# A change to a kernel

A Trainium2 kernel in raw Bass. Each change is traced through the code before it is run; then its result is given, and at the end why.

## The inputs

The reference program's inputs, by name, type and shape:

~~~text
x: float32 [100000, 128]
src: int32 [25000]
dst: int32 [25000]
edge_attr_128: float32 [25000, 128]
L0_gnn_W: float32 [128, 128]
L0_gnn_att_src: float32 [4, 32]
L0_gnn_att_dst: float32 [4, 32]
L0_gnn_bias: float32 [128]
L0_gnn_gamma: float32 [128]
L0_gnn_beta: float32 [128]
L1_gnn_Wq: float32 [3, 128, 128]
L1_gnn_bq: float32 [3, 128]
L1_gnn_Wn: float32 [3, 128, 128]
L1_gnn_bn: float32 [3, 128]
L1_gnn_We: float32 [3, 128, 128]
L1_gnn_be: float32 [3, 128]
L1_gnn_attn: float32 [3, 128]
~~~

## The kernel

This version passes the check below. Parts that the changes do not touch are left out, as marked.

~~~python
from contextlib import ExitStack
import numpy as np
import concourse.bass as bass
from concourse import mybir
P = 128
D = 128
N = 100000
E = 25000
HEADS = 4
HOPS = 3
TILE_GROUP = 4
CHUNK = TILE_GROUP * P
CHUNKS = 2 * -(-E // (2 * CHUNK))
E_PAD = CHUNKS * CHUNK
TILES = E_PAD // P
HALVES = 2
LINES = TILES // HALVES
ROWS = 8
# ... lines 19 to 22 left out
X_RING = 6
EPS = 1e-5
# ... lines 25 to 30 stand in the diff
    turns = (total - first) // ring
    with eng.Fori(0, turns) as j:
        for u in range(first, first + ring):
            visit(j * ring + u, u % ring, j + u // ring)
    for n in range(first + turns * ring, total):
        visit(n, n % ring, n // ring)
# ... lines 37 to 40 left out
def build(nc, x, src_tiles, dst_tiles, next_tiles, edge_ids, dst_lines, prev_lines, next_lines, edge_attr,
# ... lines 42 to 49 left out
    with ctx:
        def sb(name, shape, dt=f32):
            return ctx.enter_context(nc.sbuf_tensor(name, shape, dt))
# ... lines 53 to 66 left out
        h_chunks = [chunked(h_tables[0][0:E_PAD, :])] + [chunked(t[0:E_PAD, :]) for t in h_tables[1:]]
# ... lines 68 to 74 stand in the diff
        w_att = sb("w_att", [P, 4 * HEADS])
        wq_sb = sb("wq_sb", [P, HOPS, D])
        wn_sb = sb("wn_sb", [P, HOPS, D])
        we_sb = sb("we_sb", [P, HOPS, D])
# ... lines 79 to 82 left out
        attn_sb = sb("attn_sb", [P, HOPS])
# ... lines 84 to 103 left out
        last_t = sb("last_t", [P, TILES])
# ... lines 105 to 109 left out
        V = sb("V", [P, E_PAD])
        scores = sb("scores", [P, TILES, 2 * HEADS])
        coef = sb("coef", [P, TILES, 4 * HEADS])
# ... lines 113 to 116 left out
        ring_a = [ring_all[:, r] for r in range(X_RING)]
        ring_b = [sb(f"ring_b{r}", [P, TILE_GROUP, D]) for r in range(3)]
# ... lines 119 to 122 left out
        aT = sb("aT", [P, CHUNK])
        bT = sb("bT", [P, CHUNK])
        hd_pair = sb("hd_pair", [P, 2, CHUNK])
        hd_out = [hd_pair[:, r, :] for r in range(2)]
        y_sb = [sb(f"y_sb{r}", [P, TILE_GROUP, D]) for r in range(2)]
# ... lines 128 to 138 stand in the diff
        t_sb, z_sb = tz_pair[:, 0, :], tz_pair[:, 1, :]
        own_sb = [tz_pair[:, r, :] for r in range(2)]
        STATS = 3 * TILE_GROUP
        stats = sb("stats", [P, STATS, 6])
        mean = sb("mean", [P, STATS])
        gap = sb("gap", [P, STATS])
# ... lines 145 to 150 stand in the diff
        def lines_in(pair):
# ... lines 152 to 168 left out
        bank = [ctx.enter_context(nc.psum_tensor(f"bank{i}", [P, 512], f32)) for i in range(8)]
        def tile_of(b, t):
            return bank[b][:, t * P:(t + 1) * P]
# ... lines 172 to 184 left out
        staged = sem("staged")
        pool_seen, sync_seen, vector_seen = sem("pool_seen"), sem("sync_seen"), sem("vector_seen")
        pos_put, pos_got = sems("pos_put", 2), sems("pos_got", 2)
        pos_copied, pos_ready, hop1_ready = sem("pos_copied"), sem("pos_ready"), sem("hop1_ready")
        step = sem("step")
# ... lines 190 to 192 left out
        nn_y, nn_gelu, nn_out = sem("nn_y"), sem("nn_gelu"), sem("nn_out")
        nn_stored = sems("nn_stored", NODE_RING)
        xs_in, xd_in = sems("xs_in", X_RING), sems("xd_in", 3)
        l_sq, l_read, l_p = sem("l_sq"), sem("l_read"), sem("l_p")
        l_norm, l_T, l_relu, l_h = sem("l_norm"), sem("l_T"), sem("l_relu"), sem("l_h")
        l_hd, l_y, l_gelu, l_n, l_own = sem("l_hd"), sem("l_y"), sem("l_gelu"), sem("l_n"), sem("l_own")
        xd_stored, hd_stored, own_stored = sems("xd_stored", 3), sems("hd_stored", 2), sems("own_stored", 2)
        gx_in, gh_in = sems("gx_in", X_RING), sems("gh_in", 2)
        g_sq, g_read = sem("g_sq"), sem("g_read")
        g_staged, g_cT, g_cTs, g_bc, g_o = sem("g_staged"), sem("g_cT"), sem("g_cTs"), sem("g_bc"), sem("g_o")
        g_u, g_y, g_gelu, g_x1, g_n = sem("g_u"), sem("g_y"), sem("g_gelu"), sem("g_x1"), sem("g_n")
        g_h, g_hT, g_hTs, g_q, g_done = sem("g_h"), sem("g_hT"), sem("g_hTs"), sem("g_q"), sem("g_done")
        x1_stored, h1_stored = sems("x1_stored", 2), sems("h1_stored", 2)
        hs_in, ea_in = sems("hs_in", 2), sems("ea_in", 2)
        h_staged, h_T, h_Ts, h_v, h_q = sem("h_staged"), sem("h_T"), sem("h_Ts"), sem("h_v"), sem("h_q")
        h_vs, h_z, h_sc, h_scs = sem("h_vs"), sem("h_z"), sem("h_sc"), sem("h_scs")
        k_staged, k_bc, k_h, k_T, k_done = sem("k_staged"), sem("k_bc"), sem("k_h"), sem("k_T"), sem("k_done")
        k_stored, x1_in, put_done = sems("k_stored", 2), sems("x1_in", 2), sems("put_done", 2)
# ... lines 211 to 216 stand in the diff
        @block.sync
        def _(sp):
# ... lines 219 to 222 left out
            for dst, src in ((bias_bc, bias), (gamma_bc, gamma), (beta_bc, beta)):
                sp.dma_start(dst[:], src.to_broadcast([P, D])).then_inc(loaded, 16)
# ... lines 225 to 227 left out
            part = D // HEADS
# ... lines 229 to 354 left out
        def _(pool):
            def wait_count(s, value):
                pool.wait_ge(s, value)
                pool.sem_inc(pool_seen, 1)
            def stage(dst, cols_of):
                nc.gpsimd.tensor_copy(dst[:], cols_of).then_inc(staged, 1)
# ... lines 361 to 403 left out
            pool.sem_inc(pos_ready, 1)
            def get_x(n, slot, use):
# ... lines 406 to 408 left out
                pool.wait_ge(staged, 2)
                gather(lambda t: ring_a[slot][:, t, :], x, idx_a[trio], xs_in[slot])
                gather(lambda t: ring_b[trio][:, t, :], x, idx_b[trio], xd_in[trio])
                pool.sem_clear(staged)
            def get_x_again(n, slot, use):
# ... lines 414 to 416 left out
                wait_count(l_n, n - X_RING + 1)
# ... lines 418 to 422 left out
                get_x(n, n, 0)
# ... lines 424 to 430 stand in the diff
            stage_coef(0, 0)
            stage_coef(1, 1)
            visits(pool, 2, CHUNKS, 2, stage_coef_again)
            for hop in range(HOPS):
                base, uses = hop * CHUNKS, hop * CHUNKS // 2
# ... lines 436 to 445 left out
                def get_h(n, slot, use):
                    c = CHUNKS - 1 - n
                    nc.gpsimd.tensor_copy(coef_st[slot][:, :, 0], cols(inner_t, c)).then_inc(h_staged, 1)
# ... lines 449 to 458 left out
                pool.wait_ge(p2["done"], hop + 2)
                def stage_hop_coef(n, slot):
                    nc.gpsimd.tensor_copy(coef_st[slot][:, :, 0:3],
                                          coef[:, bass.ts(n, TILE_GROUP), 0:3]).then_inc(k_staged, 1)
                def stage_hop_coef_again(n, slot, use):
                    wait_count(k_bc, base + n - 1)
                    stage_hop_coef(n, slot)
# ... lines 466 to 472 left out
                def put_out(n, slot):
                    stage(idx_a[slot], cols(put_i, n))
                    pool.wait_ge(staged, 1)
                    wait_count(k_done, base + n + 1)
                    scatter(out, idx_a[slot], lambda t: h_sb[slot][:, t, :], put_done[slot])
# ... lines 478 to 497 stand in the diff
                return last
            def node_relu(n):
                act.wait_ge(nn_T, n + 1)
                nc.scalar.activation(aT[:], bank[0][:, :], ACT.Relu).then_inc(nn_relu, 1)
                nc.scalar.activation(bT[:], bank[1][:, :], ACT.Relu).then_inc(nn_relu, 1)
# ... lines 503 to 505 left out
            def node_gelu(n, slot):
                act.wait_ge(nn_y, n + 1)
                nc.scalar.activation(node_y[slot], node_y[slot], ACT.Gelu).then_inc(nn_gelu, 1)
# ... lines 509 to 522 left out
            def l_relu_x(n, par):
                act.wait_ge(l_T, n + 1)
                nc.scalar.activation(relus[par][0][:], bank[0][:, :], ACT.Relu)
                nc.scalar.activation(relus[par][1][:], bank[1][:, :], ACT.Relu).then_inc(l_relu, 1)
            def l_values(n, pair, pair_use):
                act.wait_ge(l_h, n + 1)
                act.wait_ge(hd_stored[pair], 16 * (pair_use + 1))
                copy(V[:, bass.ts(n, CHUNK)], bank[2][:, :])
                copy(hd_out[pair], bank[3][:, :]).then_inc(l_hd, 1)
# ... lines 532 to 538 left out
            def l_gelu_of(n, pair):
                act.wait_ge(l_y, n + 1)
# ... lines 541 to 554 stand in the diff
            for n in range(3):
                l_turn(n, n, 0, n)
# ... lines 557 to 563 left out
            def softmax_exps(run, heads):
                K = heads * HALVES
# ... lines 566 to 568 left out
                nc.scalar.activation(PL[:, 0:K], PL[:, 0:K], ACT.Exp).then_inc(p2["exp"], 1)
                if run == 0:
                    act.wait_ge(p2["args2"], 1)
                    nc.scalar.activation(C1[:, 0:K], C1[:, 0:K], ACT.Exp)
                    nc.scalar.activation(C2[:, 0:K], C2[:, 0:K], ACT.Exp).then_inc(p2["exp2"], 1)
# ... lines 574 to 580 stand in the diff
                           par).then_inc(g_sq, 1)
            def g_gelu_of(n, pair):
                act.wait_ge(g_y, n + 1)
# ... lines 584 to 590 stand in the diff
                act.wait_ge(g_q, n + 1)
# ... lines 592 to 601 stand in the diff
            g_coef(0)
# ... lines 603 to 613 left out
            g_rows(CHUNKS - 1, 1)
# ... lines 615 to 624 stand in the diff
                                         bias=v_bias[:, hop:hop + 1]).then_inc(h_vs, 1)
                def h_scores(n):
# ... lines 627 to 643 stand in the diff
                    k_out(0, 0)
# ... lines 645 to 647 left out
        def _(dve):
            steps = [0]
            def land(ins, meanwhile=None):
                steps[0] += 1
                at = steps[0]
                ins.then_inc(step, 1)
                if meanwhile is not None:
                    meanwhile()
                dve.wait_ge(step, at)
            def signal(ins, s):
                land(ins)
                dve.sem_inc(s, 1)
            def settle():
# ... lines 661 to 667 stand in the diff
                def chain(ins):
                    land(ins, lambda: between(at[0]))
# ... lines 670 to 686 left out
                chain(v.tensor_scalar(r.bitcast(i32), r.bitcast(i32), -1.0, RSQRT_SEED, ALU.mult, ALU.add))
                for _ in range(3):
# ... lines 689 to 696 stand in the diff
                land(last)
            def normalize(first, tiles, done):
                for i, (dst, src) in enumerate(tiles):
                    k = first + i
                    last = v.tensor_scalar(dst, src, mean[:, k:k + 1], rstd[:, k:k + 1], ALU.subtract, ALU.mult)
                signal(last, done)
# ... lines 703 to 714 left out
            land(v.memset(bias_ones[:], 0.0))
# ... lines 716 to 721 stand in the diff
            land(v.tensor_scalar(row_mean[:], row_mean[:], 1.0 / D, None, ALU.mult))
            land(v.tensor_scalar(w_mid[:], w_sb[:], row_mean[:, 0:1], None, ALU.subtract))
            land(v.tensor_scalar(bias_bc[:], bias_bc[:], row_mean[:, 1:2], None, ALU.subtract))
            for row in (0, 32, 64):
                part = bias_rows[row:row + 1, :, :]
# ... lines 727 to 754 left out
            dve.sem_inc(weights_ready, 1)
            dve.wait_ge(zeroed, 32)
            settle()
            def node_sum(n, slot):
                dve.wait_ge(nn_gelu, n + 1)
# ... lines 760 to 762 left out
                scale_shift(node_y[slot], node_tiles(slot % 2), first_r, nn_read, nn_y)
# ... lines 764 to 781 stand in the diff
                if earlier >= 1:
# ... lines 783 to 802 left out
            settle()
# ... lines 804 to 824 stand in the diff
                        v.bn_stats(stats[:, t, :], (tiles_of(ring_a[ahead]) + tiles_of(ring_b[ahead % 3]))[t])
                if later:
                    ahead_use = use + (1 if slot == X_RING - 1 else 0)
                    dve.wait_ge(xs_in[ahead], 64 * (ahead_use + 1))
                    dve.wait_ge(xd_in[ahead % 3], 64 * (of_three(ahead, ahead_use)[1] + 1))
                if earlier >= 2:
                    dve.wait_ge(l_sq, n - 1)
                norms = 3 * G if earlier >= 3 else 2 * G
                inverse_std(norms, squares[:, pair, 0:G] if earlier >= 2 else None, between=between)
                if earlier >= 1:
                    dve.wait_ge(l_T, n)
                sources = tiles_of(ring_a[slot]) + tiles_of(ring_b[slot % 3])
                normalize(0, [(xn[:, t, :], src) for t, src in enumerate(sources)], l_norm)
                if earlier >= 2:
                    l_scale(n - 2, pair, norms)
                if earlier >= 3:
                    l_apply_x1(n - 3, 1 - pair, pair_use - (2 if pair == 0 else 1))
                settle()
            dve.wait_ge(xs_in[0], 64)
# ... lines 844 to 852 stand in the diff
                l_x1(m - 3, (m - 3) % X_RING)
# ... lines 854 to 866 left out
            dve.sem_inc(hop1_ready, 1)
            def softmax(run, heads):
                K = heads * HALVES
# ... lines 870 to 939 left out
                    signal(v.tensor_tensor(C2, C2, DL[:], ALU.mult), p2["coef"])
                else:
                    land(v.reciprocal(DL[:, 0:K], DL[:, 0:K]))
                    signal(v.tensor_tensor(by_head(C1), by_head(DL), lines_bc(last_l), ALU.mult), p2["coef"])
# ... lines 944 to 954 left out
            def g_sum_part(i, n, pair, first=False):
                if i == 0:
                    v.tensor_tensor(pv[:], bank[2][:, :], V[:, bass.ts(n, CHUNK)], ALU.mult)
                elif i == 1:
                    v.tensor_tensor(own_sb[pair], bank[4][:, :], hd_out[pair], ALU.mult)
                elif i == 2:
                    start = 0.0 if first else run_sum[1 - pair][:, CHUNK - 1:CHUNK]
                    v.tensor_tensor_scan(run_sum[pair][:], bank[1][:, :], pv[:], start, ALU.mult, ALU.add)
                elif i == 4:
                    v.tensor_tensor(o_sb[pair], bank[3][:, :], run_sum[pair][:], ALU.mult).then_inc(g_o, 1)
            def g_sum_waits(n, pair, pair_use):
# ... lines 966 to 992 stand in the diff
                g_sum_part(i, 0, 0, first=True)
                land(v.memset(var_e[:, 0:1], 0.0))
            dve.wait_ge(g_sq, 1)
            g_sum_waits(1, 1, 0)
# ... lines 997 to 1012 stand in the diff
                def h_query(n, slot, first=False):
# ... lines 1014 to 1020 stand in the diff
                    dve.wait_ge(h_vs, base + n + 1)
                    dve.sem_inc(vector_seen, 1)
                    land(v.scalar_tensor_tensor(out=t_sb[:], in0=run_sum[slot][:], scalar=bq_sb[:, hop:hop + 1],
                                                in1=V[:, bass.ts(CHUNKS - 1 - n, CHUNK)], op0=ALU.add, op1=ALU.add))
                    signal(v.scalar_tensor_tensor(out=z_sb[:], in0=t_sb[:], scalar=SLOPE, in1=t_sb[:],
                                           op0=ALU.mult, op1=ALU.max), h_z)
                def h_turn(n, slot, use):
                    h_query(n, slot)
                    h_leaky(n - 1, 1 - slot)
                    settle()
                h_query(0, 0, first=True)
                settle()
                visits(dve, 1, CHUNKS, 2, h_turn)
                dve.wait_ge(h_sc, base + CHUNKS - 1)
# ... lines 1035 to 1047 stand in the diff
                    signal(v.tensor_tensor(h_sb[slot][:], rows_of(3), x1_sb[slot][:], ALU.add), k_done)
                def k_turn(n, slot, use):
                    k_sum(n, slot)
                    if hop == HOPS - 1:
                        s, u = prev(slot, use)
# ... lines 1053 to 1070 stand in the diff
                return nc.tensor.matmul(dst, lhsT, rhs, start=start, stop=stop)
            def tr(dst, src):
                k = src.shape[0]
                return nc.tensor.transpose(dst, src, ident[0:k, 0:k])
            pe.wait_ge(loaded, 16 * LOADS - 16)
            pe.wait_ge(att_loaded, 16 * 2 * HEADS)
            tr(tile_of(0, 0), w_sb[:]).then_inc(wT_done, 1)
            pe.wait_ge(wT_copied, 1)
            mm(bank[1][:, 0:2 * HEADS], wT[:], att_sb[:]).then_inc(watt_done, 1)
# ... lines 1080 to 1130 left out
            def softmax(run, heads):
# ... lines 1132 to 1158 left out
                pe.wait_ge(p2["coef"], run + 1)
# ... lines 1160 to 1163 left out
                pe.wait_ge(p2["done"], run + 1)
            pe.wait_ge(l_hd, CHUNKS)
            pe.wait_ge(l_n, CHUNKS)
            softmax(0, HEADS)
# ... lines 1168 to 1180 stand in the diff
                    pe.wait_ge(g_read, n)
# ... lines 1182 to 1188 left out
            def g_turned(n, slot):
                pe.wait_ge(g_h, n + 1)
# ... lines 1191 to 1193 left out
            def g_query(n):
                pe.wait_ge(g_hTs, n + 1)
                mm(bank[7][:, :], wq_sb[:, 0, :], aT[:]).then_inc(g_q, 1)
            def g_turn(n, slot, use, earlier=3):
                g_bcast(n + 1, 1 - slot)
                if earlier >= 4:
                    pe.wait_ge(g_done, n - 3)
                if earlier >= 3:
                    g_query(n - 3)
                g_project(n, slot, first=earlier == 0)
                if earlier >= 2:
                    g_turned(n - 2, slot)
# ... lines 1206 to 1217 left out
            for hop in range(HOPS):
                base, uses = hop * CHUNKS, hop * CHUNKS // 2
                if hop:
# ... lines 1221 to 1250 stand in the diff
                softmax(hop + 1, 1)
# ... lines 1252 to 1261 stand in the diff
                    if not first:
                        pe.wait_ge(k_done, base + n)
# ... lines 1264 to 1276 stand in the diff
_SHAPES = ["x", "src_tiles", "dst_tiles", "next_tiles", "edge_ids", "dst_lines", "prev_lines", "next_lines",
           "edge_attr", "W", "att", "bias", "gamma", "beta", "Wq", "Wn", "We", "bq", "bn", "be", "attn",
           "ident", "sel"]
def kernel(**inputs):
# ... lines 1281 to 1284 left out
    given = {k: _np.asarray(v) for k, v in inputs.items()}
# ... lines 1286 to 1289 left out
    def lines(a):
        return a.reshape(HALVES, LINES, P).transpose(1, 0, 2)
# ... lines 1292 to 1301 stand in the diff
        "dst_lines": lines(dst), "prev_lines": lines(before), "next_lines": lines(after),
        "edge_attr": given["edge_attr_128"], "W": given["L0_gnn_W"],
        "att": _np.stack([given["L0_gnn_att_src"], given["L0_gnn_att_dst"]]),
# ... lines 1305 to 1311 stand in the diff
    for name in _SHAPES:
        a = _np.ascontiguousarray(data[name])
# ... lines 1314 to 1318 left out
~~~

## The check

Each version is built for the chip and then run in the instruction-level simulator with its race detector on. The run must end, and the outputs must be finite and agree with the reference within bounds. A version can fail by a data race, a semaphore race, a deadlock, NaN or inf, wrong values, a read of memory that it has not written, or a refusal by the build. The simulator fills memory that was never written with NaN and refuses most reads of bytes that still belong to an earlier tile.

## Change 1, to the kernel above

~~~diff
--- before.py
+++ after.py
@@ -25,6 +25,7 @@
 NONE = -1e30
 SKIP = 1 << 20
 SLOPE = 0.2
+PARTS = 3
 RSQRT_SEED = float(0x5F3759DF)
 assert (N - (BLOCKS - 1) * BLOCK) % ROWS == 0
 def visits(eng, first, total, ring, visit):
@@ -68,7 +69,9 @@
         own_chunks = chunked(h_tables[0][E_PAD:2 * E_PAD, :])
         hd_chunks = hd_feat.rearrange("f (c e) -> c f e", e=CHUNK)
         ident = sb("ident", [P, P])
-        sel = sb("sel", [4 * HEADS, 4, P])
+        sel = sb("sel", [PARTS * 4 * HEADS, 4, P])
+        sel_bf = sb("sel_bf", [PARTS * 4 * HEADS, 4, P], bf16)
+        ident_bf = sb("ident_bf", [P, P], bf16)
         w_sb = sb("w_sb", [P, D])
         wT = sb("wT", [P, D])
         att_sb = sb("att_sb", [P, 2 * HEADS])
@@ -128,11 +131,15 @@
         x1_sb = [sb(f"x1_sb{r}", [P, TILE_GROUP, D]) for r in range(2)]
         h_sb = [sb(f"h_sb{r}", [P, TILE_GROUP, D]) for r in range(2)]
         coef_st = [sb(f"coef_st{r}", [P, TILE_GROUP, 4 * HEADS]) for r in range(2)]
+        coef_parts = [sb(f"coef_parts{r}", [P, TILE_GROUP, PARTS * 4 * HEADS], bf16) for r in range(2)]
+        coef_wide = sb("coef_wide", [P, TILE_GROUP, 4 * HEADS])
         coefT = sb("coefT", [4 * HEADS, CHUNK])
+        coefT_bf = sb("coefT_bf", [PARTS * 4 * HEADS, CHUNK], bf16)
         pv = sb("pv", [P, CHUNK])
         run_pair = sb("run_pair", [P, 2, CHUNK])
         run_sum = [run_pair[:, r, :] for r in range(2)]
         relus = [(aT, bT), (run_pair[:, 0, :], run_pair[:, 1, :])]
+        turned = [(aT, bT), tuple(y[:].rearrange("p t d -> p (t d)") for y in y_sb)]
         o_pair = sb("o_pair", [P, 2, CHUNK])
         o_sb = [o_pair[:, r, :] for r in range(2)]
         tz_pair = sb("tz_pair", [P, 2, CHUNK])
@@ -145,6 +152,8 @@
         var_e = sb("var_e", [P, 16])
         rstd = sb("rstd", [P, 16])
         nwt = sb("nwt", [P, 16])
+        h_scale = sb("h_scale", [P, 2, TILE_GROUP])
+        h_shift = sb("h_shift", [P, 2, TILE_GROUP])
         squares = sb("squares", [P, 2, ROWS])
         KH = HEADS * HALVES
         SL = ring_all[:, 0:4].rearrange("p r t d -> p (r t) d")[0:LINES]
@@ -211,6 +220,8 @@
         p2 = {n: sem(f"p2_{n}") for n in ("lines", "local", "rows", "opened", "carried", "args", "exp", "den",
                                           "drows", "dopened", "dcarried", "args2", "exp2", "coef", "back", "done")}
         LOADS = 21
+        K_BANKS = (0, 4)
+        HOP_BANKS = (0, 5)
         def prev(slot, use):
             return 1 - slot, use - (1 if slot == 0 else 0)
         block = ctx.enter_context(nc.Block())
@@ -424,7 +435,21 @@
             visits(pool, X_RING, CHUNKS, X_RING, get_x_again)
             pool.wait_ge(p2["done"], 1)
             def stage_coef(n, slot):
-                nc.gpsimd.tensor_copy(coef_st[slot][:], coef[:, bass.ts(n, TILE_GROUP), :]).then_inc(g_staged, 1)
+                rest, K = coef_st[slot], 4 * HEADS
+                stage(rest, coef[:, bass.ts(n, TILE_GROUP), :])
+                pool.wait_ge(staged, 1)
+                for i in range(PARTS):
+                    part = coef_parts[slot][:, :, i * K:(i + 1) * K]
+                    if i == PARTS - 1:
+                        nc.gpsimd.tensor_copy(part, rest[:]).then_inc(g_staged, 1)
+                        break
+                    nc.gpsimd.tensor_copy(part, rest[:]).then_inc(staged, 1)
+                    pool.wait_ge(staged, 3 * i + 2)
+                    nc.gpsimd.tensor_copy(coef_wide[:], part).then_inc(staged, 1)
+                    pool.wait_ge(staged, 3 * i + 3)
+                    nc.gpsimd.tensor_tensor(rest[:], rest[:], coef_wide[:], ALU.subtract).then_inc(staged, 1)
+                    pool.wait_ge(staged, 3 * i + 4)
+                pool.sem_clear(staged)
             def stage_coef_again(n, slot, use):
                 wait_count(g_cT, n - 1)
                 stage_coef(n, slot)
@@ -478,20 +503,26 @@
                     pool.sem_clear(staged)
                 stage_hop_coef(0, 0)
                 stage_hop_coef(1, 1)
-                put_out(0, 0)
-                stage_hop_coef_again(2, 0, 1)
-                put_out(1, 1)
+                for n in (2, 3):
+                    stage_hop_coef_again(n, n % 2, 1)
+                    put_out(n - 2, n % 2)
                 def last_turns(n, slot, use):
                     stage_hop_coef_again(n, slot, use)
-                    wait_count(put_done[1 - slot], 64 * (use - (1 if slot == 0 else 0)))
-                    put_out(n - 1, 1 - slot)
-                visits(pool, 3, CHUNKS, 2, last_turns)
-                pool.wait_ge(put_done[1], 64 * (CHUNKS // 2 - 1))
-                put_out(CHUNKS - 1, 1)
+                    wait_count(put_done[slot], 64 * (use - 1))
+                    put_out(n - 2, slot)
+                visits(pool, 4, CHUNKS, 2, last_turns)
+                for n in (CHUNKS - 2, CHUNKS - 1):
+                    pool.wait_ge(put_done[n % 2], 64 * (CHUNKS // 2 - 1))
+                    put_out(n, n % 2)
         @block.scalar
         def _(act):
             def copy(dst, src):
                 return nc.scalar.activation(dst, src, ACT.Copy)
+            def h_of(pair):
+                for t in range(TILE_GROUP):
+                    last = nc.scalar.activation(h_sb[pair][:, t, :], x1_sb[pair][:, t, :], ACT.Relu,
+                                                bias=h_shift[:, pair, t:t + 1], scale=h_scale[:, pair, t:t + 1])
+                return last
             def squares_of(tiles, junk, par):
                 for t, src in enumerate(tiles):
                     last = nc.scalar.activation(junk[:, t, :], src, ACT.Square, accum_out=squares[:, par, t:t + 1])
@@ -541,14 +572,14 @@
                 nc.scalar.activation(y_sb[pair][:], y_sb[pair][:], ACT.Gelu).then_inc(l_gelu, 1)
             def l_relu_of(n, pair):
                 act.wait_ge(l_n, n + 1)
-                nc.scalar.activation(h_sb[pair][:], h_sb[pair][:], ACT.Relu).then_inc(l_own, 1)
+                h_of(pair).then_inc(l_own, 1)
             def l_turn(n, slot, use, earlier=3):
                 pair, pair_use = of_two(slot, use)
                 l_relu_x(n, pair)
+                if earlier >= 2:
+                    l_gelu_of(n - 2, pair)
                 if earlier >= 1:
                     l_values(n - 1, *prev(pair, pair_use))
-                if earlier >= 2:
-                    l_gelu_of(n - 2, pair)
                 l_squares(n, pair)
                 if earlier >= 3:
                     l_relu_of(n - 3, 1 - pair)
@@ -574,7 +605,7 @@
             softmax_exps(0, HEADS)
             def g_coef(n):
                 act.wait_ge(g_cT, n + 1)
-                copy(coefT[:], bank[0][0:4 * HEADS, :]).then_inc(g_cTs, 1)
+                copy(coefT_bf[:], bank[0][0:PARTS * 4 * HEADS, :]).then_inc(g_cTs, 1)
             def g_squares(n, par):
                 act.wait_ge(g_u, n + 1)
                 squares_of([tile_of(5, t) for t in range(TILE_GROUP)], xn[:, 0:TILE_GROUP, :],
@@ -584,7 +615,7 @@
                 nc.scalar.activation(y_sb[pair][:], y_sb[pair][:], ACT.Gelu).then_inc(g_gelu, 1)
             def g_rows(n, pair):
                 act.wait_ge(g_n, n + 1)
-                nc.scalar.activation(h_sb[pair][:], h_sb[pair][:], ACT.Relu).then_inc(g_h, 1)
+                h_of(pair).then_inc(g_h, 1)
                 act.wait_ge(g_hT, n + 1)
                 copy(aT[:], bank[6][:, :]).then_inc(g_hTs, 1)
             def g_queries(n):
@@ -592,10 +623,10 @@
                 copy(V[:, bass.ts(n, CHUNK)], bank[7][:, ::-1]).then_inc(g_done, 1)
             def g_turn(n, slot, use, earlier=3):
                 g_coef(n + 1)
+                if earlier >= 1:
+                    g_gelu_of(n - 1, 1 - slot)
                 if earlier >= 3:
                     g_queries(n - 3)
-                if earlier >= 1:
-                    g_gelu_of(n - 1, 1 - slot)
                 g_squares(n, slot)
                 if earlier >= 2:
                     g_rows(n - 2, slot)
@@ -615,10 +646,12 @@
             g_queries(CHUNKS - 1)
             for hop in range(HOPS):
                 base, uses = hop * CHUNKS, hop * CHUNKS // 2
-                def h_first(n):
+                def h_copies(n, slot):
                     act.wait_ge(h_T, base + n + 1)
-                    copy(aT[:], bank[0][:, :])
-                    copy(bT[:], bank[1][:, :]).then_inc(h_Ts, 1)
+                    for i in range(2):
+                        last = copy(turned[slot][i][:], bank[HOP_BANKS[slot] + i][:, :])
+                    last.then_inc(h_Ts, 1)
+                def h_values(n):
                     act.wait_ge(h_v, base + n + 1)
                     act.wait_ge(h_q, base + n + 1)
                     nc.scalar.activation(V[:, bass.ts(CHUNKS - 1 - n, CHUNK)], bank[3][:, :], ACT.Identity,
@@ -627,17 +660,22 @@
                     act.wait_ge(h_sc, base + n + 1)
                     copy(scores[:, bass.ts(CHUNKS - 1 - n, TILE_GROUP), 0], bank[4][:, 0:TILE_GROUP]).then_inc(h_scs, 1)
                 def h_turn(n, slot, use):
-                    h_first(n)
-                    h_scores(n - 1)
-                h_first(0)
-                visits(act, 1, CHUNKS, 2, h_turn)
+                    h_copies(n, slot)
+                    h_values(n - 1)
+                    h_scores(n - 2)
+                h_copies(0, 0)
+                h_copies(1, 1)
+                h_values(0)
+                visits(act, 2, CHUNKS, 2, h_turn)
+                h_values(CHUNKS - 1)
+                h_scores(CHUNKS - 2)
                 h_scores(CHUNKS - 1)
                 softmax_exps(hop + 1, 1)
                 if hop < HOPS - 1:
                     def k_out(n, slot):
                         act.wait_ge(k_T, base + n + 1)
                         copy(h_sb[slot][:], rows_of(3))
-                        copy(V[:, bass.ts(n, CHUNK)], bank[4][:, ::-1]).then_inc(k_done, 1)
+                        copy(V[:, bass.ts(n, CHUNK)], bank[7][:, ::-1]).then_inc(k_done, 1)
                     def k_out_again(n, slot, use):
                         act.wait_ge(k_stored[slot], 16 * (uses + use))
                         k_out(n, slot)
@@ -661,7 +699,7 @@
                 steps[0] = 0
                 dve.sem_clear(step)
             v = nc.vector
-            def inverse_std(norms, sums=None, keep=None, between=lambda i: None):
+            def inverse_std(norms, sums=None, between=lambda i: None):
                 w = norms + (0 if sums is None else sums.shape[1])
                 va, r, t = var_e[:, 0:w], rstd[:, 0:w], nwt[:, 0:w]
                 at = [0]
@@ -689,8 +727,14 @@
                     chain(v.scalar_tensor_tensor(out=t, in0=r, scalar=-0.5, in1=r, op0=ALU.mult, op1=ALU.mult))
                     chain(v.tensor_tensor(t, t, va, ALU.mult))
                     chain(v.scalar_tensor_tensor(out=r, in0=t, scalar=1.5, in1=r, op0=ALU.add, op1=ALU.mult))
-                if keep is not None:
-                    land(v.tensor_tensor(rstd[:, 0:norms], rstd[:, 0:norms], keep, ALU.mult))
+            def h_norm(first, pair, done, keep=None):
+                scale = h_scale[:, pair, :]
+                if keep is None:
+                    land(v.tensor_copy(scale, rstd[:, first:first + TILE_GROUP]))
+                else:
+                    land(v.tensor_tensor(scale, rstd[:, first:first + TILE_GROUP], keep, ALU.mult))
+                v.scalar_tensor_tensor(out=h_shift[:, pair, :], in0=mean[:, first:first + TILE_GROUP], scalar=-1.0,
+                                       in1=scale, op0=ALU.mult, op1=ALU.mult).then_inc(done, 1)
             def measure(first, tiles):
                 for i, src in enumerate(tiles):
                     last = v.bn_stats(stats[:, first + i, :], src)
@@ -716,6 +760,8 @@
             for row in (0, 32, 64):
                 land(v.memset(bias_ones[row:row + 1, :], 1.0))
             dve.wait_ge(loaded, 16 * LOADS - 16)
+            land(v.tensor_copy(sel_bf[:], sel[:]))
+            land(v.tensor_copy(ident_bf[:], ident[:]))
             land(v.tensor_scalar(middle[:], ident[:], -1.0 / D, None, ALU.add))
             land(v.tensor_reduce(row_mean[:, 0:1], w_sb[:], AX.X, ALU.add))
             land(v.tensor_reduce(row_mean[:, 1:2], bias_bc[:], AX.X, ALU.add))
@@ -764,18 +810,18 @@
             def node_turn(n, slot, use, earlier=3, later=True):
                 back3, back2, ahead = ((slot + k) % NODE_RING for k in (-3, -2, 1))
                 def between(i):
-                    if i < 4 and earlier >= 3:
-                        two = slice(2 * i, 2 * i + 2)
+                    if i >= 11 and earlier >= 3:
+                        if i == 11:
+                            dve.wait_ge(nn_gelu, n - 2)
+                        two = slice(2 * (i - 11), 2 * (i - 11) + 2)
                         last = v.tensor_tensor(node_y[back3][:, two, :], node_y[back3][:, two, :],
                                                node_x[back3][:, two, :], ALU.add)
-                        if i == 3:
+                        if i == 14:
                             last.then_inc(nn_out, 1)
-                    elif 4 <= i < 4 + ROWS and later:
+                    if 4 <= i < 4 + ROWS and later:
                         v.bn_stats(stats[:, i - 4, :], node_x[ahead][:, i - 4, :])
                 if later:
                     dve.wait_ge(nx_in[ahead], 16 * (use + (2 if slot == NODE_RING - 1 else 1)))
-                if earlier >= 3:
-                    dve.wait_ge(nn_gelu, n - 2)
                 if earlier >= 2:
                     dve.wait_ge(nn_sq, n - 1)
                 inverse_std(ROWS, squares[:, slot % 2, :] if earlier >= 2 else None, between=between)
@@ -804,21 +850,23 @@
             G = TILE_GROUP
             def tiles_of(a):
                 return [a[:, t, :] for t in range(G)]
-            def l_x1(n, slot):
+            def l_x1(n, slot, first=False):
                 pair = slot % 2
                 dve.wait_ge(l_gelu, n + 1)
+                if not first:
+                    dve.wait_ge(l_own, n - 1)
                 land(v.tensor_tensor(x1_sb[pair][:], y_sb[pair][:], ring_a[slot], ALU.add))
                 measure(2 * G, tiles_of(x1_sb[pair]))
             def l_scale(n, pair, first_r):
                 scale_shift(y_sb[pair][:], [wide_tile(pair, t)[:, 0:D] for t in range(G)], first_r, l_read, l_y)
             def l_apply_x1(n, pair, pair_use):
                 dve.wait_ge(own_stored[pair], 16 * (pair_use + 1))
-                normalize(2 * G, list(zip(tiles_of(h_sb[pair]), tiles_of(x1_sb[pair]))), l_n)
-            def l_turn(n, slot, use, earlier=3, later=True):
+                h_norm(2 * G, pair, l_n)
+            def l_turn(n, slot, use, earlier=5, later=True):
                 pair, pair_use = of_two(slot, use)
                 ahead = (slot + 1) % X_RING
                 if earlier >= 3:
-                    l_x1(n - 3, (slot - 3) % X_RING)
+                    l_x1(n - 3, (slot - 3) % X_RING, first=earlier < 5)
                 def between(i):
                     if later and 4 <= i < 4 + 2 * G:
                         t = i - 4
@@ -844,9 +892,9 @@
             dve.wait_ge(xd_in[0], 64)
             measure(0, tiles_of(ring_a[0]) + tiles_of(ring_b[0]))
             settle()
-            for n in range(3):
+            for n in range(5):
                 l_turn(n, n, 0, n)
-            visits(dve, 3, CHUNKS - 1, X_RING, l_turn)
+            visits(dve, 5, CHUNKS - 1, X_RING, l_turn)
             n = CHUNKS - 1
             l_turn(n, n % X_RING, n // X_RING, later=False)
             for m in range(CHUNKS, CHUNKS + 3):
@@ -966,27 +1014,28 @@
                 dve.wait_ge(g_bc, n + 1)
                 dve.wait_ge(gh_in[pair], 16 * (pair_use + 1))
                 dve.sem_inc(vector_seen, 1)
-            def g_x1_of(n, slot, use):
+            def g_x1_of(n, slot, use, first=False):
                 pair, pair_use = of_two(slot, use)
                 dve.wait_ge(g_gelu, n + 1)
                 dve.wait_ge(gx_in[slot], 16 * (use + 1))
                 dve.wait_ge(x1_stored[pair], 16 * (pair_use + 1))
+                if not first:
+                    dve.wait_ge(g_h, n - 1)
                 signal(v.tensor_tensor(x1_sb[pair][:], y_sb[pair][:], ring_a[slot], ALU.add), g_x1)
                 measure(0, tiles_of(x1_sb[pair]))
             def g_scale(n, pair, first_r):
                 scale_shift(y_sb[pair][:], [tile_of(5, t) for t in range(G)], first_r, g_read, g_y)
-            def g_apply_x1(pair, pair_use):
+            def g_apply_x1(n, pair, pair_use):
                 dve.wait_ge(h1_stored[pair], 16 * (pair_use + 1))
-                normalize(0, list(zip(tiles_of(h_sb[pair]), tiles_of(x1_sb[pair]))), g_n)
-            def g_turn(n, slot, use):
+                h_norm(0, pair, g_n, keep=last_t[:, bass.ts(n, TILE_GROUP)])
+            def g_turn(n, slot, use, first=False):
                 pair, pair_use = of_two(slot, use)
-                g_x1_of(n - 2, (slot - 2) % X_RING, use - (1 if slot < 2 else 0))
+                g_x1_of(n - 2, (slot - 2) % X_RING, use - (1 if slot < 2 else 0), first)
                 dve.wait_ge(g_sq, n)
                 g_sum_waits(n, pair, pair_use)
-                inverse_std(G, squares[:, 1 - pair, 0:G], keep=last_t[:, bass.ts(n - 2, TILE_GROUP)],
-                            between=lambda i: g_sum_part(i, n, pair))
+                inverse_std(G, squares[:, 1 - pair, 0:G], between=lambda i: g_sum_part(i, n, pair))
                 g_scale(n - 1, 1 - pair, G)
-                g_apply_x1(pair, pair_use - 1)
+                g_apply_x1(n - 2, pair, pair_use - 1)
                 settle()
             g_sum_waits(0, 0, 0)
             for i in range(5):
@@ -997,16 +1046,18 @@
             inverse_std(0, squares[:, 0, 0:G], between=lambda i: g_sum_part(i, 1, 1))
             g_scale(0, 0, 0)
             settle()
-            visits(dve, 2, CHUNKS, X_RING, g_turn)
+            for n in (2, 3):
+                g_turn(n, n, 0, first=True)
+            visits(dve, 4, CHUNKS, X_RING, g_turn)
             n = CHUNKS
             g_x1_of(n - 2, (n - 2) % X_RING, (n - 2) // X_RING)
             dve.wait_ge(g_sq, n)
-            inverse_std(G, squares[:, 1, 0:G], keep=last_t[:, bass.ts(n - 2, TILE_GROUP)])
+            inverse_std(G, squares[:, 1, 0:G])
             g_scale(n - 1, 1, G)
-            g_apply_x1(0, CHUNKS // 2 - 1)
+            g_apply_x1(n - 2, 0, CHUNKS // 2 - 1)
             g_x1_of(n - 1, (n - 1) % X_RING, (n - 1) // X_RING)
-            inverse_std(G, keep=last_t[:, bass.ts(n - 1, TILE_GROUP)])
-            g_apply_x1(1, CHUNKS // 2 - 1)
+            inverse_std(G)
+            g_apply_x1(n - 1, 1, CHUNKS // 2 - 1)
             settle()
             for hop in range(HOPS):
                 base, uses = hop * CHUNKS, hop * CHUNKS // 2
@@ -1014,7 +1065,7 @@
                     dve.wait_ge(h_T, base + n + 1)
                     dve.sem_inc(vector_seen, 1)
                     start = 0.0 if first else run_sum[1 - slot][:, 0:1]
-                    signal(v.tensor_tensor_scan(run_sum[slot][:, ::-1], bank[2][:, ::-1],
+                    signal(v.tensor_tensor_scan(run_sum[slot][:, ::-1], bank[HOP_BANKS[slot] + 2][:, ::-1],
                                          V[:, bass.ts(CHUNKS - 1 - n, CHUNK)], start,
                                          ALU.mult, ALU.add), h_q)
                 def h_leaky(n, slot):
@@ -1035,13 +1086,21 @@
                 h_leaky(CHUNKS - 1, 1)
                 settle()
                 softmax(hop + 1, 1)
-                def k_sum(n, slot, first=False):
-                    dve.wait_ge(k_bc, base + n + 1)
-                    land(v.tensor_tensor(pv[:], bank[1][:, :], V[:, bass.ts(n, CHUNK)], ALU.mult))
+                pvs = (pv, t_sb)
+                def k_weigh(n, slot):
+                    return v.tensor_tensor(pvs[slot][:], bank[K_BANKS[slot] + 1][:, :], V[:, bass.ts(n, CHUNK)],
+                                           ALU.mult)
+                def k_sum(n, slot, first=False, later=True):
+                    if later:
+                        dve.wait_ge(k_bc, base + n + 2)
+                        dve.sem_inc(vector_seen, 1)
                     start = 0.0 if first else run_sum[1 - slot][:, CHUNK - 1:CHUNK]
-                    land(v.tensor_tensor_scan(run_sum[slot][:], bank[0][:, :], pv[:], start, ALU.mult, ALU.add))
-                    signal(v.scalar_tensor_tensor(out=o_sb[slot][:], in0=run_sum[slot][:], scalar=0.0, in1=bank[2][:, :],
-                                           op0=ALU.max, op1=ALU.mult), k_h)
+                    b = K_BANKS[slot]
+                    land(v.tensor_tensor_scan(run_sum[slot][:], bank[b][:, :], pvs[slot][:], start,
+                                              ALU.mult, ALU.add),
+                         (lambda: k_weigh(n + 1, 1 - slot)) if later else None)
+                    signal(v.scalar_tensor_tensor(out=o_sb[slot][:], in0=run_sum[slot][:], scalar=0.0,
+                                                  in1=bank[b + 2][:, :], op0=ALU.max, op1=ALU.mult), k_h)
                 def k_final(n, slot, use):
                     dve.wait_ge(k_T, base + n + 1)
                     dve.wait_ge(x1_in[slot], 16 * (use + 1))
@@ -1053,18 +1112,24 @@
                         dve.wait_ge(put_done[s], 64 * u)
                         k_final(n - 1, s, u)
                     settle()
+                dve.wait_ge(k_bc, base + 1)
+                land(k_weigh(0, 0))
                 k_sum(0, 0, first=True)
                 settle()
                 if hop < HOPS - 1:
-                    visits(dve, 1, CHUNKS, 2, k_turn)
+                    visits(dve, 1, CHUNKS - 1, 2, k_turn)
+                    k_sum(CHUNKS - 1, 1, later=False)
+                    settle()
                     continue
                 for n in (1, 2):
                     k_sum(n, n % 2)
                     k_final(n - 1, (n - 1) % 2, 0)
                     settle()
-                visits(dve, 3, CHUNKS, 2, k_turn)
-                dve.wait_ge(put_done[1], 64 * (CHUNKS // 2 - 1))
-                k_final(CHUNKS - 1, 1, CHUNKS // 2 - 1)
+                visits(dve, 3, CHUNKS - 1, 2, k_turn)
+                k_sum(CHUNKS - 1, 1, later=False)
+                for n in (CHUNKS - 2, CHUNKS - 1):
+                    dve.wait_ge(put_done[n % 2], 64 * (CHUNKS // 2 - 1))
+                    k_final(n, n % 2, CHUNKS // 2 - 1)
         @block.tensor
         def _(pe):
             def mm(dst, lhsT, rhs, start=True, stop=True):
@@ -1168,13 +1233,13 @@
             def g_bcast(n, slot, first=False):
                 pe.wait_ge(g_staged, n + 1)
                 for t in range(TILE_GROUP):
-                    last = tr(bank[0][0:4 * HEADS, t * P:(t + 1) * P], coef_st[slot][:, t, :])
+                    last = mm(bank[0][0:PARTS * 4 * HEADS, t * P:(t + 1) * P], coef_parts[slot][:, t, :], ident_bf[:])
                 last.then_inc(g_cT, 1)
                 pe.wait_ge(g_cTs, n + 1)
                 if not first:
                     pe.wait_ge(g_o, n)
                 for q in range(4):
-                    last = mm(bank[1 + q][:, :], sel[:, q, :], coefT[:])
+                    last = mm(bank[1 + q][:, :], sel_bf[:, q, :], coefT_bf[:])
                 last.then_inc(g_bc, 1)
             def g_project(n, slot, first=False):
                 if not first:
@@ -1221,30 +1286,39 @@
                     pe.wait_ge(k_done, base)
                 else:
                     pe.wait_ge(g_done, CHUNKS)
-                def h_values(n, slot, use, first=False):
+                def h_turned(n, slot, use, first=False):
                     pe.wait_ge(hs_in[slot], 64 * (uses + use + 1))
                     pe.wait_ge(ea_in[slot], 32 * (uses + use + 1))
                     pe.wait_ge(h_staged, base + n + 1)
                     if not first:
-                        pe.wait_ge(h_q, base + n)
+                        pe.wait_ge(h_q, base + n - 1)
+                    b = HOP_BANKS[slot]
                     for t in range(TILE_GROUP):
-                        tr(tile_of(0, t), ring_a[slot][:, t, :])
-                        tr(tile_of(1, t), ring_b[slot][:, t, :])
-                        last = tr(tile_of(2, t), coef_st[slot][:, t, 0:1].to_broadcast([P, P]))
+                        tr(tile_of(b, t), ring_a[slot][:, t, :])
+                        tr(tile_of(b + 1, t), ring_b[slot][:, t, :])
+                        last = tr(tile_of(b + 2, t), coef_st[slot][:, t, 0:1].to_broadcast([P, P]))
                     last.then_inc(h_T, 1)
+                def h_values(n, slot, first=False):
                     pe.wait_ge(h_Ts, base + n + 1)
-                    mm(bank[3][:, :], wn_sb[:, hop, :], aT[:], True, False)
-                    mm(bank[3][:, :], we_sb[:, hop, :], bT[:], False, True).then_inc(h_v, 1)
+                    if not first:
+                        pe.wait_ge(h_vs, base + n)
+                    mm(bank[3][:, :], wn_sb[:, hop, :], turned[slot][0][:], True, False)
+                    mm(bank[3][:, :], we_sb[:, hop, :], turned[slot][1][:], False, True).then_inc(h_v, 1)
                 def h_score(n):
                     pe.wait_ge(h_z, base + n + 1)
                     for t in range(TILE_GROUP):
                         last = mm(bank[4][:, t:t + 1], z_sb[:, t * P:(t + 1) * P], attn_sb[:, hop:hop + 1])
                     last.then_inc(h_sc, 1)
                 def h_turn(n, slot, use):
-                    h_values(n, slot, use)
-                    h_score(n - 1)
-                h_values(0, 0, 0, first=True)
-                visits(pe, 1, CHUNKS, 2, h_turn)
+                    h_turned(n, slot, use)
+                    h_values(n - 1, 1 - slot)
+                    h_score(n - 2)
+                h_turned(0, 0, 0, first=True)
+                h_turned(1, 1, 0, first=True)
+                h_values(0, 0, first=True)
+                visits(pe, 2, CHUNKS, 2, h_turn)
+                h_values(CHUNKS - 1, 1)
+                h_score(CHUNKS - 2)
                 pe.wait_ge(h_scs, base + CHUNKS - 1)
                 h_score(CHUNKS - 1)
                 pe.wait_ge(h_scs, base + CHUNKS)
@@ -1252,10 +1326,10 @@
                 def k_bcast(n, slot, first=False):
                     pe.wait_ge(k_staged, base + n + 1)
                     if not first:
-                        pe.wait_ge(k_h, base + n)
+                        pe.wait_ge(k_h, base + n - 1)
                     for q in range(3):
                         for t in range(TILE_GROUP):
-                            last = tr(tile_of(q, t), coef_st[slot][:, t, q:q + 1].to_broadcast([P, P]))
+                            last = tr(tile_of(K_BANKS[slot] + q, t), coef_st[slot][:, t, q:q + 1].to_broadcast([P, P]))
                     last.then_inc(k_bc, 1)
                 def k_rows(n, slot, first=False):
                     pe.wait_ge(k_h, base + n + 1)
@@ -1264,13 +1338,13 @@
                     for t in range(TILE_GROUP):
                         last = tr(tile_of(3, t), o_sb[slot][:, t * P:(t + 1) * P])
                     if hop < HOPS - 1:
-                        last = mm(bank[4][:, :], wq_sb[:, hop + 1, :], o_sb[slot][:])
+                        last = mm(bank[7][:, :], wq_sb[:, hop + 1, :], o_sb[slot][:])
                     last.then_inc(k_T, 1)
                 def k_turn(n, slot, use):
                     k_bcast(n, slot)
                     k_rows(n - 1, 1 - slot)
                 k_bcast(0, 0, first=True)
-                k_bcast(1, 1)
+                k_bcast(1, 1, first=True)
                 k_rows(0, 0, first=True)
                 visits(pe, 2, CHUNKS, 2, k_turn)
                 k_rows(CHUNKS - 1, 1)
@@ -1292,10 +1366,10 @@
     dst = pad(given["dst"], N)
     ends = _np.full(1, -1, dst.dtype)
     after, before = _np.concatenate([dst[1:], ends]), _np.concatenate([ends, dst[:-1]])
-    sel = _np.zeros((4 * HEADS, 4, D), _np.float32)
+    sel = _np.zeros((PARTS, 4 * HEADS, 4, D), _np.float32)
     for q in range(4):
         for h in range(HEADS):
-            sel[q * HEADS + h, q, h * D // HEADS:(h + 1) * D // HEADS] = 1
+            sel[:, q * HEADS + h, q, h * D // HEADS:(h + 1) * D // HEADS] = 1
     data = {
         "x": given["x"], "src_tiles": tiles(pad(given["src"], 0)), "dst_tiles": tiles(dst),
         "next_tiles": tiles(after), "edge_ids": tiles(_np.arange(E_PAD, dtype=_np.int32)),
@@ -1305,7 +1379,8 @@
         "bias": given["L0_gnn_bias"][None], "gamma": given["L0_gnn_gamma"][None], "beta": given["L0_gnn_beta"][None],
         "Wq": given["L1_gnn_Wq"], "Wn": given["L1_gnn_Wn"], "We": given["L1_gnn_We"],
         "bq": given["L1_gnn_bq"].T, "bn": given["L1_gnn_bn"].T, "be": given["L1_gnn_be"].T,
-        "attn": given["L1_gnn_attn"].T, "ident": _np.eye(P, dtype=_np.float32), "sel": sel,
+        "attn": given["L1_gnn_attn"].T, "ident": _np.eye(P, dtype=_np.float32),
+        "sel": sel.reshape(PARTS * 4 * HEADS, 4, D),
     }
     nc = _bacc.Bacc("TRN2", target_bir_lowering=False, num_devices=1)
     arrays, args = {}, []
~~~

### Trace

**Step 1. The diff, hunk by hunk.**
- `PARTS = 3`; `sel` grows to 48 rows; `sel_bf` and `ident_bf` are new bf16 tiles.
- `coef_parts` (two slots), `coef_wide` and `coefT_bf` are new. `turned` pairs `(aT, bT)` with the two flattened `y_sb`. `h_scale` and `h_shift` are new.
- `K_BANKS = (0, 4)`, `HOP_BANKS = (0, 5)`.
- Pool: `stage_coef` splits fp32 into three bf16 parts, counting on `staged`. Last-hop `put_out` moves to n-2.
- Scalar: `h_of` replaces the plain Relu; gelu moves ahead in `l_turn` and `g_turn`; `coefT_bf` is copied from `bank[0][0:48]`; the hop loop becomes `h_copies(n)`, `h_values(n-1)`, `h_scores(n-2)`; `k_out` reads bank 7.
- Vector: `keep` leaves `inverse_std`; `h_norm` is new; node residual work moves to i 11..14; `l_x1` waits on `l_own` and `g_x1_of` on `g_h`; the hop scan reads `HOP_BANKS[slot] + 2`; `k_weigh` runs one chunk ahead.
- Tensor: `g_bcast` in bf16, `h_turned` split from `h_values`, `h_score(n-2)`, rotating k banks.
- Host: `sel` is repeated three times and reshaped.

**Step 2. `stage_coef` count.** `stage` gives staged 1. Part 0 gives 2, the wide copy 3, the subtract 4, each followed by its wait. Part 1 gives 5, 6, 7. Part 2 increments `g_staged`, and `sem_clear` follows the satisfied wait for 7. `coef_parts[slot]` is rewritten after `wait_count(g_cT, n - 1)`, so its PE reader of n-2 has finished. The counts agree.

**Step 3. bf16 broadcast shapes.** lhsT `coef_parts[slot][:, t, :]` is [128, 48] and rhs `ident_bf` is [128, 128], giving [48, 128] fp32 in bank 0. Then lhsT [48, 128] with rhs [48, 512] fills one bank. The three parts sum through the repeated `sel` rows, and the scalar copy of bf16-valued data loses nothing. `bf16` is named in left-out lines; no fault can be asserted there.

**Step 4. `h_norm` and `h_of`.** The shift is -mean·scale, so Relu(x·scale + shift) equals the earlier value, `keep` included. `land` covers `h_scale` before `h_shift` reads it. Can Vector overwrite `x1_sb[pair]` while Scalar still reads it? In `l_x1(2)` at turn 5 the wait is `l_own >= 1`, which is chunk 0's `h_of`; turns 3 and 4 are the first uses. In `g_x1_of(n)`, `g_h >= n - 1` covers chunk n-2. `own_stored` and `h1_stored` follow the stores of `h_sb`, hence the reads of `h_scale`. Ordered.

**Step 5. Swapped gelu.** Scalar g turn n needs `g_y >= n` from Vector turn n, which needs `g_gelu >= n - 1` and `g_sq >= n` from Scalar turn n-1, `g_bc >= n + 1` from PE turn n-1 and `g_h >= n - 3` from Scalar turn n-2. No cycle appears. In the l loop, `l_y` comes from Vector turn n, whose printed waits do not include `l_hd`.

**Step 6. Node residual at i 11..14.** Does the chain reach 14? The loop gives nine chains and the seed one; the earlier ones are in left-out lines. The new statistics are written from i = 4, which fits steps 0..3 consuming them, a shift at 4, the seed at 5 and 6..14 for the loop. Nothing printed contradicts it.

**Step 7. Hop banks.** Slot 0 uses banks 0, 1, 2 and slot 1 uses 5, 6, 7. `h_turned(n)` waits `h_q >= base + n - 1` for the scan of n-2, and PE's earlier `h_values(n-2)` waited on `h_Ts` for the two copies. Bank 3 has `pe.wait_ge(h_vs, base + n)`. `turned[slot]` is rewritten after `h_v` for n-2, already waited by Scalar. These are ordered. Banks 3 to 7 are therefore settled except bank 4.

**Step 8. `z_sb` in the hop loop.** One buffer: Vector writes it in `h_leaky`, PE reads it in `h_score`. What holds `h_leaky(1)` behind `h_score(0)` at base 0?

PE issues turned0, turned1, values0, then turn 2: turned2, values1, score0. Scalar issues copies0, copies1, values0, then copies2, values1, scores0. Vector turn 1 is query1, leaky0; turn 2 is query2, leaky1.

- query2 waits `h_T >= 3`, which is turned2. That precedes score0 on PE.
- leaky1 waits `h_vs >= 2`, which is Scalar's values1, released by PE's values1 through `h_v >= 2`. That also precedes score0.
- `h_q` belongs to Vector itself.

So the write `out=z_sb[:]` for chunk 1 waits on nothing later than values1, while score0 is issued after values1 and still reads chunk 0. Formerly `h_T >= n + 2` came from a transpose issued after `h_score(n-1)`; the skew of one turn removes that edge. The Trainium skill's overview of engines as independent processors says unsynchronised access by two engines to one memory is a real hazard. PE's queue order does not bind Vector.

Middle trip n = 20: leaky(20) in Vector turn 21 waits `h_T >= 22` and `h_vs >= 21`; score(19) sits after values(20) in PE turn 21. The same gap. Only the last trip has an explicit wait, `dve.wait_ge(h_sc, base + CHUNKS - 1)`, which guards leaky(49).

**Step 9. Bank 4.** Does PE's score1 wait for Scalar's copy of score0? In turn 3 PE waits `h_q >= 2`, `h_Ts >= 3` (copies2), `h_vs >= 2` (values1) and `h_z >= 2`. All of these come before scores0 in Scalar's stream; `h_scs` is waited only before `h_score(CHUNKS - 1)` and after it. The matmul into bank 4 and the Scalar read of bank 4 are unordered: a second conflict, and the PSUM page of the Trainium skill makes a simultaneous TensorE write and ScalarE read of one bank and quadrant an error.

**Step 10. Could other waits close these?** `hs_in`, `ea_in` and `h_staged` concern gathers and staging. Their producers are partly left out, but a wait there would have to hold for `h_sc` or `h_scs`. Even a hold on turned3 would not order leaky1, which needs only turned2 and values1.

**Step 11. k loop, briefly.** `k_bcast(n)` waits `k_h >= base + n - 1`, covering both slot banks of n-2. `k_weigh(n+1)` follows `k_bc >= base + n + 2`. For the last hop, `put_out(n-2)` needs `k_final(n-2)`, which Vector reaches in turn n-1. No cycle is found.

**Step 12. Weighing.** Earlier phases show no fault in printed lines. The first fault met is the unordered `z_sb` write against PE's read in hop 0, from chunk 1 on, followed by bank 4 at score1. Both are missing orderings on every trip, so the race detector should report them before any value is compared. The forecast is a data race.

Verdict before the run: it fails with a data race (chance of passing: 8 in 100).

### Result

The version failed with a data race.

~~~text
RaceCondition: Single-core race (core 0)
WRITE(tz_pair) without proper synchronization with prior op READ(tz_pair) which is PE instruction #3965, but this WRITE is only synchronized with PE instructions through #3964.
Prior Instruction I-8694 :  PE Matmult wait:S[h_z]>=R[PE_tmp_8672] out=[dt.float32@bank4_set:[[512, 128], [1, 1]]] in=[dt.float32@attn_sb_set:[[3, 128], [1, 1]], dt.float32@tz_pair_set+512:[[1024, 128], [1, 128]]] start_tensor_calc=True stop_tensor_calc=True tile_size=(128, 128) tile_position=(0, 0) 
Current Instruction I-7334 : DVE TensorScalarPtr wait:S[step]>=2 out=[dt.float32@tz_pair_set+512:[[1024, 128], [1, 512]]] in=[dt.float32@tz_pair_set:[[1024, 128], [1, 512]], 0.2, dt.float32@tz_pair_set:[[1024, 128], [1, 512]]] op0=AluOpType.mult reverse0=False op1=AluOpType.max reverse1=False apply_transpose=False is_tensor_scalar_addr=False is_scalar_tensor_tensor=True is_tensor_tensor_scan=False negate_second_output=False  update:S[step]++1
~~~

## Trying a fix

Step 8 found this fault: I-8694 is PE's `h_score` Matmult reading `tz_pair_set+512`, which is `z_sb`; I-7334 is DVE's `h_leaky` max, held only by `step` and covering PE through #3964, not #3965. Step 9's bank 4 slip needs `h_scs` too.

~~~diff
--- before.py
+++ after.py
@@ -1070,4 +1070,5 @@
                                          ALU.mult, ALU.add), h_q)
                 def h_leaky(n, slot):
+                    dve.wait_ge(h_sc, base + n)
                     dve.wait_ge(h_vs, base + n + 1)
                     dve.sem_inc(vector_seen, 1)
@@ -1307,4 +1308,5 @@
                 def h_score(n):
                     pe.wait_ge(h_z, base + n + 1)
+                    pe.wait_ge(h_scs, base + n)
                     for t in range(TILE_GROUP):
                         last = mm(bank[4][:, t:t + 1], z_sb[:, t * P:(t + 1) * P], attn_sb[:, hop:hop + 1])
~~~

`h_leaky(n)` now follows `h_score(n - 1)`, and `h_score(n)` follows Scalar's copy of chunk n-1. The new edges point only to earlier chunks: score n-1 needs leaky n-1 and scores n-2, both one turn back, so no cycle appears. At n = 0 the counts equal `base`, already reached. The main remaining risk is a fault in the later k loop, or in left-out lines, that this race hid; the printed k waits look sound. Chance of passing: 77 in 100.

The patched version passed the check.

The pass confirms that the new order closes the race without a deadlock; no chip ran it, and the bank 4 wait was not tested alone. "held only by `step`" is false: `h_vs` and `h_T` also held that write, but not behind the score. The patch cures the fault. `z_sb` stays single, so its write for chunk n has to follow score n-1; the wait also holds the `t_sb` write, whose bytes that score does not read. The printed `base + CHUNKS - 1` waits become redundant.

## Why change 1 failed

A wait orders a write behind a read only if the increment it counts comes from that read or from work that is ordered after it, on any engine. The Trainium skill's architecture overview calls unsynchronised access by two engines a real hazard, so a chip could score overwritten values; not run. Before the change, bank 4 was protected by PE's `h_Ts` wait, whose copies Scalar issued after the previous chunk's `h_scores`.

The trace in hindsight. The trace's forecast was right, and step 8 decided it.

Step 12 is false in "missing orderings on every trip": leaky 49 waited for `h_sc` and score 49 for `h_scs`, so writes 1 to 48 of `z_sb` and scores 1 to 48 into bank 4 are loose in each hop.

Step 9's "All of these come before scores0 in Scalar's stream" is false: `h_q` and `h_z` are Vector's increments. They need at most values 1, so its conclusion stands. No run shows the bank 4 fault; the patched version closes it with `pe.wait_ge(h_scs, base + n)`.

Step 11's "both slot banks" is a miscount: `k_bcast` writes three banks per slot. The wait covers all three, so its conclusion stands.

Step 6's chain indices and step 3's `bf16` rested on left-out lines; the patched version's pass contains both.

To carry over. When a change moves one engine's read of a buffer later, recount which wait still orders the writer's next write behind that read, and do the same for the PSUM bank the read's result goes to.
